# A change to a kernel

A Trainium2 kernel in raw Bass for eight cores. Each change is traced through the code before it is run; then its result is given, and at the end why.

## The inputs

From the reference program:

~~~python
kernel_name = 'mk_seq_postln_d1_jaxref_2048_64ac91'
~~~

The reference program's inputs, by name, type and shape, before any split over the cores:

~~~text
L0_attn_x: float32 [1, 8192, 2048]
L0_attn_Wq: float32 [2048, 2048]
L0_attn_Wk: float32 [2048, 2048]
L0_attn_Wv: float32 [2048, 2048]
L0_attn_Wo: float32 [2048, 2048]
L0_attn_dog_params: float32 [32, 7]
L0_attn_sinks: float32 [32]
L0_ffn_weight: float32 [2048, 2048]
L0_ffn_lora_A: float32 [8, 16, 2048]
L0_ffn_lora_B: float32 [8, 2048, 16]
L0_ffn_router_w: float32 [8, 2048]
~~~

## The kernel

This version passes the check below. Parts that the changes do not touch are left out, as marked.

~~~python
import numpy as np
import contextlib
import collections
import concourse.bass as bass
import concourse.mybir as mybir
from concourse.bass_utils import run_bass_kernel_spmd
F32 = mybir.dt.float32
BF16 = mybir.dt.bfloat16
ALU = mybir.AluOpType
ACT = mybir.ActivationFunctionType
NCORES = 8
DM = 2048
TOWN = 1024
TALL = 1536
NPAIR = 16
NI = 16
BIG = 1.0e30
HUGE = 3.0e38
EPS = 1e-5
SCALE = 64 ** -0.5
SQ2 = float(np.sqrt(2.0))
GW = 768
ENGINE_SEM = {"T": "sT", "V": "sV", "S": "sS", "G": "sG"}
DMA_RING = {"Y": [f"dY{i}" for i in range(12)], "G": [f"dG{i}" for i in range(16)]}
ALL_SEMS = list(ENGINE_SEM.values()) + DMA_RING["Y"] + DMA_RING["G"]
class Plan:
    def __init__(self):
        self.queue = {e: [] for e in "TVSGY"}
        self.value = {s: 0 for s in ALL_SEMS}
        self.waited = {e: {} for e in "TVSGY"}
        self.turn = {"Y": 0, "G": 0}
    def put(self, eng, fn, after=(), mark=False, dma=False):
        after = [t for t in after if t is not None]
        signal = None
        if dma:
            ring = DMA_RING[eng]
            sem = ring[self.turn[eng] % len(ring)]
            self.turn[eng] += 1
            if self.value[sem]:
                after.append((sem, self.value[sem]))
            self.value[sem] += 16
            signal = (sem, 16)
        elif mark:
            sem = ENGINE_SEM[eng]
            self.value[sem] += 1
            signal = (sem, 1)
        waits = []
        for s, v in after:
            if eng == "T" and s == "sT":
                continue
            if self.waited[eng].get(s, 0) < v:
                self.waited[eng][s] = v
                waits.append((s, v))
        self.queue[eng].append((fn, waits, signal))
        return (signal[0], self.value[signal[0]]) if signal else None
    def emit(self, block, sems):
        def runner(items):
            def run(eng):
                for fn, waits, signal in items:
                    for s, v in waits:
                        eng.wait_ge(sems[s], v)
                    ins = fn(eng)
                    if signal is not None:
                        ins.then_inc(sems[signal[0]], signal[1])
            return run
        block.tensor(runner(self.queue["T"]))
# ... lines 67 to 70 left out
class Feed:
    def __init__(self):
        self.work = collections.deque()
        self.debt = 0.0
    def add(self, name, gen):
        self.work.append((name, gen))
    def one(self):
        try:
            self.debt -= next(self.work[0][1])
        except StopIteration:
            self.work.popleft()
    def run(self, cols):
        self.debt += cols
        while self.work and self.debt > 0:
            self.one()
        if not self.work:
            self.debt = 0.0
    def until(self, names):
        while any(name in names for name, _ in self.work):
            self.one()
    def drain(self):
        while self.work:
            self.one()
        self.debt = 0.0
def build_program(nc):
    x_in = nc.dram_tensor("xt", [3 * 128, NI * 512], F32, kind="ExternalInput")
    xr_in = nc.dram_tensor("xr", [TOWN, DM], F32, kind="ExternalInput")
    wq_in = nc.dram_tensor("wq", [NPAIR * 128, NI * 128], F32, kind="ExternalInput")
    wk_in = nc.dram_tensor("wk", [NPAIR * 128, NI * 128], F32, kind="ExternalInput")
    wv_in = nc.dram_tensor("wv", [8 * 128, NI * 256], F32, kind="ExternalInput")
    wo_in = nc.dram_tensor("wo", [4 * 128, NI * 512], F32, kind="ExternalInput")
    wt_in = nc.dram_tensor("wt", [4 * 128, NI * 512], F32, kind="ExternalInput")
    ar_in = nc.dram_tensor("ar", [128, NI * 136], F32, kind="ExternalInput")
    bt_in = nc.dram_tensor("bt", [128, DM], F32, kind="ExternalInput")
    dog_in = nc.dram_tensor("dog", [32, 8], F32, kind="ExternalInput")
    snk_in = nc.dram_tensor("snk", [128, 32], F32, kind="ExternalInput")
    cid_in = nc.dram_tensor("cid", [32, 4], F32, kind="ExternalInput")
    y_out = nc.dram_tensor("y", [TOWN, DM], F32, kind="ExternalOutput")
    g_dram = nc.dram_tensor("gscr", [2 * 32, GW], F32, kind="Internal")
    NB = 106400
    sb = nc.alloc_sbuf_tensor("sb", [128, NB], BF16)
    sf = sb.bitcast(F32)
    NF = NB // 2
    top = [0]
    def take(n):
        off = top[0]
        top[0] += (n + 15) // 16 * 16
        assert top[0] <= NB, top[0]
        return off
    XT = [take(8192) for _ in range(3)]
    AT = take(16384)
    WO0 = take(8192)
    LATE0 = top[0]
    WK, WQ = [0, 0], [0, 0]
    WK[0], WQ[0] = take(2048), take(2048)
    WK[1], WQ[1] = take(2048), take(2048)
    WV = [take(4096) for _ in range(2)]
    LATE1 = top[0]
    KT = [take(1536) for _ in range(2)]
    QT = [take(1024) for _ in range(2)]
    VS = [take(3072) for _ in range(2)]
    PB = [[take(642) for _ in range(3)], [take(642) for _ in range(6)]]
    PT = [[take(2560) for _ in range(2)] for _ in range(2)]
    BI = [[take(2 * 642) for _ in range(2)] for _ in range(2)]
    HB = [[take(2 * 512) for _ in range(2)] for _ in range(2)]
    SX = [take(2 * 642) for _ in range(2)]
    LATE2 = top[0]
    IDB = take(128)
    NSK = take(2 * 32)
    STA = [take(2 * 8) for _ in range(4)]
    LNS = [take(2 * 32) for _ in range(8)]
    DGP = SX[1]
    SETUP = PT[0][0]
    WO = [WO0] + XT
    R1 = [WV[0], WK[0], WV[1], WK[1]] + [LATE1 + 4096 * t for t in range(4)]
    WT = [LATE1 + 16384, WO0, XT[0], XT[1]]
    ART = LATE1 + 16384 + 8192
    BTT = ART + 2176
    YB = [BTT + 2048, BTT + 4096]
    SCX = [YB[1] + 2048 + 128 * k for k in range(4)]
    SCT = [SCX[3] + 128 + 128 * k for k in range(8)]
    RTS = [SCT[7] + 128 + 128 * k for k in range(2)]
    assert LATE0 + 16384 <= LATE1 and RTS[1] + 128 <= LATE2
    def b(off, *dims, row=0, rows=128):
        return bass.AP(sb, row * NB + off, [[NB, rows]] + [list(d) for d in dims])
    def f(off, *dims, row=0, rows=128):
        return bass.AP(sf, row * NF + off // 2, [[NF, rows]] + [list(d) for d in dims])
    ctx = contextlib.ExitStack()
    psP = [ctx.enter_context(nc.psum_tensor(f"psP{i}", [128, 512], F32)) for i in range(3)]
    psT = ctx.enter_context(nc.psum_tensor("psT", [128, 1024], BF16))
    psS = [ctx.enter_context(nc.psum_tensor(f"psS{i}", [128, 1024], F32)) for i in range(2)]
    sems = {s: ctx.enter_context(nc.semaphore(s)) for s in ALL_SEMS}
    def p(t, off, *dims, row=0, rows=128):
        pitch = 1024 if t is psT or t is psS[0] or t is psS[1] else 512
        return bass.AP(t, row * pitch + off, [[pitch, rows]] + [list(d) for d in dims])
    plan = Plan()
    put = plan.put
    def load_cast(dst, src, row0, cols, width, after=(), c0=0):
        return put("G", lambda g: g.dma_start(
            out=b(dst, [1, width]),
            in_=bass.AP(src, row0 * cols + c0, [[cols, 128], [1, width]])),
            after=after, dma=True)
    wk_tok, wq_tok, wv_tok = {}, {}, {}
    wk_done, wq_done, wv_done = {}, {}, {}
    x_tok = [[None] * 4 for _ in range(3)]
    def load_wk(pr):
        wk_tok[pr] = [load_cast(WK[pr % 2] + 512 * j, wk_in, pr * 128, NI * 128, 512,
                                after=[wk_done.get(pr - 2)], c0=512 * j) for j in range(4)]
    def load_wq(pr):
        wq_tok[pr] = [load_cast(WQ[pr % 2] + 512 * j, wq_in, pr * 128, NI * 128, 512,
                                after=[wq_done.get(pr - 2)], c0=512 * j) for j in range(4)]
    def load_wv(g):
        wv_tok[g] = [load_cast(WV[g % 2] + 512 * j, wv_in, g * 128, NI * 256, 512,
                               after=[wv_done.get(g - 2)], c0=512 * j) for j in range(8)]
    def load_x(blk):
        for q in range(4):
            x_tok[blk][q] = load_cast(XT[blk] + q * 2048, x_in, blk * 128, NI * 512, 2048,
                                      c0=q * 2048)
# ... lines 189 to 195 left out
    def fill_zero(g):
        regs["zero"] = g.alloc_register("fillzero")
        return g.reg_mov(regs["zero"], 0.0)
# ... lines 199 to 202 left out
        base=0, channel_multiplier=1), after=[t_i0], mark=True)
    DST, TA, TB, GG, GH = [SETUP + 2 * GW * k for k in range(5)]
# ... lines 205 to 215 left out
    def col(k, n=1, step=1):
        return f(DGP + 2 * k, [step, n], rows=32)
    def vop(fn, *after):
        return put("V", fn, after=after, mark=True)
    def sop(fn, *after):
        return put("S", fn, after=after, mark=True)
    t_neg = vop(lambda v: v.tensor_scalar_mul(f(NSK, [1, 32]), f(NSK, [1, 32]), -1.0), t_snk)
# ... lines 223 to 231 left out
    tl = sop(lambda s: s.activation(lz, dz, ACT.Ln), t)
# ... lines 233 to 247 left out
    t_fl = vop(lambda v: v.tensor_scalar(flg, col(8), 0.0, BIG, ALU.is_equal, ALU.mult), t_cid)
    def row(off, c0=0, n=GW):
        return f(off + 2 * c0, [1, n], rows=32)
    t1 = sop(lambda s: s.activation(row(TA), row(DST), ACT.Square, bias=col(26),
                                    scale=col(24)), t_dst, t_ab)
    t1 = sop(lambda s: s.activation(row(TA), row(TA), ACT.Exp, scale=-1.0), t1)
    t2 = sop(lambda s: s.activation(row(TB), row(DST), ACT.Square, bias=col(27),
                                    scale=col(25)), t_dst, t_ab)
    t2 = sop(lambda s: s.activation(row(TB), row(TB), ACT.Exp, scale=-1.0), t2)
# ... lines 257 to 263 left out
    t_g = [put("Y", lambda y, k=k: y.dma_start(
        out=bass.AP(g_dram, k * 32 * GW, [[GW, 32], [1, GW]]), in_=row([GG, GH][k])),
        after=[t_gh], dma=True) for k in range(2)]
    t_pz = [vop(lambda v, k=k: v.memset(p(psS[k], 192 + 640, [1, 1]), 0.0)) for k in range(2)]
    bias_tok, halo_tok = {}, {}
    ttr_last, ttr_halo_last, sink_tok = {}, {}, {}
    def load_bias(pr, gate=None):
        for hh in range(2):
            h = 2 * pr + hh
            sink_tok[pr, hh] = put("S", lambda s, h=h, pr=pr, hh=hh: s.activation(
                f(BI[pr % 2][hh] + 2 * 640, [1, 1]), f(NSK + 2 * h, [1, 1]), ACT.Copy),
                after=[t_neg, ttr_last.get(pr - 2)], mark=True)
            bias_tok[pr, hh] = put("Y", lambda y, h=h, pr=pr, hh=hh: y.dma_start(
                out=f(BI[pr % 2][hh], [1, 640]),
                in_=bass.AP(g_dram, h * GW, [[1, 128], [1, 640]])),
                after=[t_g[0], ttr_last.get(pr - 2), gate], dma=True)
            halo_tok[pr, hh] = put("Y", lambda y, h=h, pr=pr, hh=hh: y.dma_start(
                out=f(HB[pr % 2][hh], [1, 512]),
                in_=bass.AP(g_dram, (32 + h) * GW, [[1, 128], [1, 512]])),
                after=[t_g[1], ttr_halo_last.get(pr - 2), gate], dma=True)
    load_bias(0)
    banks = list(psP)
    bank_free = dict.fromkeys(range(3))
    bank_ready = collections.deque(range(3))
    def next_bank():
        k = bank_ready.popleft()
        return k, banks[k]
    def release(k, tok):
        bank_free[k] = tok
        bank_ready.append(k)
        return tok
    def bank_ap(bank, *dims, rows=128):
        tens, off = bank if isinstance(bank, tuple) else (bank, 0)
        return p(tens, off, *dims, rows=rows)
    k_tok, q_tok, v_tok = {}, {}, {}
    s_last, pv_last = {}, {}
    def k_group(pr, blk):
        k, bank = next_bank()
        for i in range(NI):
            tok = put("T", lambda t, i=i: t.matmul(
                bank_ap(bank, [1, 512]), b(WK[pr % 2] + i * 128, [1, 128]),
                b(XT[blk] + i * 512, [1, 512]), start=(i == 0), stop=(i == NI - 1)),
                after=[wk_tok[pr][i // 4], x_tok[blk][i // 4], bank_free[k]], mark=(i == NI - 1))
            yield 512
        wk_done[pr] = tok
        k_tok[pr, blk] = release(k, put("S", lambda s: s.activation(
            b(KT[pr % 2] + blk * 512, [1, 512]), bank_ap(bank, [1, 512]), ACT.Copy),
            after=[tok, s_last.get(pr - 2)], mark=True))
    def q_group(pr, blk):
        k, bank = next_bank()
        for i in range(NI):
            tok = put("T", lambda t, i=i: t.matmul(
                bank_ap(bank, [1, 512]), b(WQ[pr % 2] + i * 128, [1, 128]),
                b(XT[blk + 1] + i * 512, [1, 512]), start=(i == 0), stop=(i == NI - 1)),
                after=[wq_tok[pr][i // 4], x_tok[blk + 1][i // 4], bank_free[k]],
                mark=(i == NI - 1))
            yield 512
        wq_done[pr] = tok
        q_tok[pr, blk] = release(k, put("S", lambda s: s.activation(
            b(QT[pr % 2] + blk * 512 + 127, [128, 4], [-1, 128]),
            bank_ap(bank, [128, 4], [1, 128]), ACT.Copy,
            scale=-SCALE), after=[tok, s_last.get(pr - 2)], mark=True))
    def v_group(g, tile):
        k, bank = next_bank()
        blk, part = tile // 4, tile % 4
        for i in range(NI):
            tok = put("T", lambda t, i=i: t.matmul(
                bank_ap(bank, [1, 256]), b(XT[blk] + i * 512 + part * 128, [1, 128]),
                b(WV[g % 2] + i * 256, [1, 256]), start=(i == 0), stop=(i == NI - 1)),
                after=[wv_tok[g][i // 2], x_tok[blk][i // 4], bank_free[k]], mark=(i == NI - 1))
            yield 256
        wv_done[g] = tok
        v_tok[g, tile] = release(k, put("S", lambda s: s.activation(
            b(VS[g % 2] + tile * 256, [1, 256]), bank_ap(bank, [1, 256]), ACT.Copy),
            after=[tok, pv_last.get(2 * g - 3)], mark=True))
    steps = [(pr, n, c) for pr in range(NPAIR) for n in range(2) for c in range(4)]
    s_tok, e_tok, norm_tok, tr_tok = {}, {}, {}, {}
    at_tok = {}
    def scores(u):
        pr, n, c = steps[u]
        tile = n * 4 + c
        for part in range(2):
            for hh in range(2):
                c0, w = 320 * part, 320
                s_tok[u, hh] = put("T", lambda t, hh=hh, c0=c0, w=w: t.matmul(
                    p(psS[hh], 192 + c0, [1, w]),
                    b(QT[pr % 2] + tile * 128, [1, 128], row=64 * hh, rows=64),
                    b(KT[pr % 2] + tile * 128 + c0, [1, w], row=64 * hh, rows=64),
                    start=True, stop=True, tile_position=(64 * hh, 0)),
                    after=[k_tok[pr, n], k_tok[pr, n + 1], q_tok[pr, n], t_pz[hh],
                           ttr_tok.get((u - 1, hh))], mark=(part == 1))
        s_last[pr] = s_tok[u, 1]
    def bias_min(u, hh):
        pr, n, c = steps[u]
        st = STA[u % 4]
        sx = SX[hh]
        halo = (4 - c) * 128 if n == 0 else 0
        first = None
        if halo:
            first = put("V", lambda v: v.tensor_tensor_reduce(
                out=f(sx, [1, halo]), in0=p(psS[hh], 192, [1, halo]),
                in1=f(HB[pr % 2][hh], [1, halo]), scale=1.0, scalar=HUGE,
                op0=ALU.add, op1=ALU.min, accum_out=f(st + 4 * hh, [1, 1])),
                after=[s_tok[u, hh], halo_tok[pr, hh], e_tok.get((u - 1, hh))], mark=True)
            ttr_halo_last[pr] = first
        init = f(st + 4 * hh, [1, 1]) if halo else HUGE
        ttr_last[pr] = ttr_tok[u, hh] = put("V", lambda v: v.tensor_tensor_reduce(
            out=f(sx + 2 * halo, [1, 641 - halo]), in0=p(psS[hh], 192 + halo, [1, 641 - halo]),
            in1=f(BI[pr % 2][hh] + 2 * halo, [1, 641 - halo]), scale=1.0, scalar=init,
            op0=ALU.add, op1=ALU.min, accum_out=f(st + 4 * hh + 2, [1, 1])),
            after=[s_tok[u, hh], bias_tok[pr, hh], sink_tok[pr, hh], first,
                   e_tok.get((u - 1, hh))], mark=True)
    ttr_tok = {}
    def pslot(u, hh):
        return PB[hh][u % (3, 6)[hh]]
    def by_dma(u, hh):
        return hh == 1 and 0 < steps[u][0] < 15
    def exponent(u, hh):
        st = STA[u % 4]
        e_tok[u, hh] = put("S", lambda s: s.activation(
            b(pslot(u, hh), [1, 641]), f(SX[hh], [1, 641]), ACT.Exp,
            bias=f(st + 4 * hh + 2, [1, 1]), scale=-1.0,
            accum_out=f(st + 8 + 2 * hh, [1, 1])),
            after=[ttr_tok[u, hh], tr_tok.get((u - (3, 6)[hh], hh))], mark=True)
    def normalise(u):
        st = STA[u % 4]
        rec = put("V", lambda v: v.reciprocal(f(st + 12, [1, 2]), f(st + 8, [1, 2])),
                  after=[e_tok[u, 0], e_tok[u, 1]], mark=True)
        for hh in range(2):
            pb = pslot(u, hh)
            norm_tok[u, hh] = put("V", lambda v, hh=hh, pb=pb: v.tensor_scalar_mul(
                b(pb, [1, 640]), b(pb, [1, 640]), f(st + 12 + 2 * hh, [1, 1])),
                after=[rec, e_tok[u, hh]], mark=True)
            if by_dma(u, hh):
                pr, n, c = steps[u]
                pt_tok[u, hh] = tr_tok[u, hh] = put("Y", lambda y, hh=hh, pb=pb, n=n, c=c:
                    y.dma_start_transpose(out=b(PT[n][hh] + c * 640, [128, 5], [1, 128]),
                                          in_=b(pb, [1, 640])),
                    after=[norm_tok[u, hh], pv_last.get((pr - 1, n))], dma=True)
    def transpose(u, hh):
        for k in range(5):
            tr_tok[u, hh] = put("T", lambda t, k=k: t.transpose(
                p(psT, k * 128, [1, 128]), b(pslot(u, hh) + k * 128, [1, 128]),
                b(IDB, [1, 128])), after=[norm_tok[u, hh], psT_free[0], t_id],
                mark=(k == 4))
    psT_free = [None]
    pt_tok = {}
    def unload(u, hh):
        pr, n, c = steps[u]
        dst = b(PT[n][hh] + c * 640, [1, 640])
        src = p(psT, 0, [1, 640])
        after = [tr_tok[u, hh], pv_last.get((pr - 1, n))]
        if hh == 1:
            tok = put("V", lambda v: v.tensor_copy(dst, src), after=after, mark=True)
        else:
            tok = put("S", lambda s: s.activation(dst, src, ACT.Copy), after=after, mark=True)
        pt_tok[u, hh] = psT_free[0] = tok
    def pv(pr, n):
        g = pr // 2
        u = pr * 8 + n * 4
        k, bank = next_bank()
        ready = [pt_tok[u + c, hh] for c in range(4) for hh in range(2)]
        for kb in (3, 4, 2, 5, 1, 6, 0, 7):
            c0, c1 = max(0, kb - 4), min(3, kb)
            for hh in range(2):
                tok = put("T", lambda t, hh=hh, kb=kb, c0=c0, c1=c1: t.matmul(
                    p(bank, c0 * 128, [1, (c1 - c0 + 1) * 128], row=64 * hh, rows=64),
                    b(VS[g % 2] + (n * 4 + kb) * 256 + ((2 * pr + hh) % 4) * 64, [1, 64]),
                    b(PT[n][hh] + c0 * 640 + (kb - c0) * 128, [512, c1 - c0 + 1], [1, 128]),
                    start=(kb == 3), stop=(kb == 7), tile_position=(0, 64 * hh)),
                    after=ready + [v_tok[g, n * 4 + kb], bank_free[k]], mark=(kb == 7))
        pv_last[pr, n] = tok
        if n == 1:
            pv_last[pr] = tok
        at_tok[pr, n] = release(k, put("V", lambda v: v.tensor_copy(
            b(AT + pr * 1024 + n * 512, [1, 512]), p(bank, 0, [1, 512])),
            after=[tok], mark=True))
    wo_tok, wt_tok = {}, {}
    wo_done = {}
    r_tok = {}
    ln_tok = {}
    stat_tok = {}
    def wo_mm(t, oc, i, k, bank, first, last):
        return put("T", lambda e: e.matmul(
            bank_ap(bank, [1, 512]), b(AT + i * 1024 + t * 128, [1, 128]),
            b(WO[oc] + i * 512, [1, 512]), start=first, stop=last),
            after=[wo_tok[oc][i], at_tok[i, t // 4], bank_free[k]], mark=last)
    def wo_group(t, oc, i0=0, i1=NI):
        k, bank = next_bank()
        for i in range(i0, i1):
            tok = wo_mm(t, oc, i, k, bank, i == i0, i == i1 - 1)
            yield 512
        wo_done[oc] = tok
        add_chunk(t, oc, k, bank, tok, 0, i1 == NI)
        if i1 == NI:
            left[t] -= 1
            if not left[t]:
                norm1(t)
    left = [4] * 8
    def add_chunk(t, oc, k, bank, tok, which, whole=True):
        rc = R1[t] + oc * 1024
        r = release(k, put("V", lambda v: v.tensor_tensor(
# ... lines 466 to 470 left out
        stat_tok[t] = put("V", lambda v: v.bn_stats(
            f(LNS[t] + 12 * oc, [1, 6]), f(rc, [1, 512])), after=[r], mark=True)
    def ln_scales(t, which):
        ls = LNS[t]
        a = put("V", lambda v: v.bn_aggr(f(ls + 48, [1, 2]), f(ls, [1, 24])),
                after=[stat_tok[t]], mark=True)
        e = put("V", lambda v: v.tensor_scalar_add(f(ls + 52, [1, 1]), f(ls + 50, [1, 1]), EPS),
                after=[a], mark=True)
# ... lines 479 to 483 left out
    def norm1(t):
        ls = LNS[t]
        rs = ln_scales(t, 0)
        ln_tok[t] = r_tok[t] = put("V", lambda v: v.tensor_scalar(
            f(R1[t], [1, DM]), f(R1[t], [1, DM]), f(ls + 48, [1, 1]), f(ls + 56, [1, 1]),
            ALU.subtract, ALU.mult), after=[rs, stat_tok[t]], mark=True)
        if t in (4, 5):
            y_cast(t)
    def y_cast(t):
        yb_tok[t] = put("S", lambda s: s.activation(b(YB[t % 2], [1, DM]), f(R1[t], [1, DM]),
                                                    ACT.Copy),
                        after=[ln_tok[t], yb_free[t % 2], late_tok[0]], mark=True)
    yt_tok = {}
    def y_transpose(t, half):
        for k in range(8):
            tok = put("T", lambda e, k=k: e.transpose(
# ... lines 500 to 510 left out
    def router(t):
        k, bank = next_bank()
        for i in range(NI):
            tok = put("T", lambda e, i=i: e.matmul(
                bank_ap(bank, [1, 136]), b(AT + i * 1024 + t * 128, [1, 128]),
                b(ART + i * 136, [1, 136]), start=(i == 0), stop=(i == NI - 1)),
                after=[art_tok[0], yt_tok[t], bank_free[k]], mark=(i == NI - 1))
        rs = RTS[t % 2]
        tens, off = bank if isinstance(bank, tuple) else (bank, 0)
        lg, mx, rep, mr, ex, wd = (f(rs + 16 * j, [1, 8]) for j in range(6))
        nm, dn = f(rs + 96, [1, 1]), f(rs + 98, [1, 1])
        w1 = vop(lambda v: v.tensor_copy(lg, p(tens, off, [1, 8])), tok, scx_tok.get(t - 2))
        w2 = vop(lambda v: v.max(out=mx, in_=lg), w1)
        w3 = vop(lambda v: v.tensor_copy(f(rs + 32, [1, 2]), f(rs + 16, [1, 2])), w2, t_rep[t % 2])
# ... lines 525 to 537 left out
    def scx_transpose(t):
        tok = put("T", lambda e: e.transpose(
            p(psT, 0, [1, 128]), b(SCX[t % 4], [1, 128]), b(IDB, [1, 128])),
            after=[scx_tok[t], psT_free[0], t_id], mark=True)
        scx_free[t % 4] = tok
        sct_tok[t] = psT_free[0] = put("S", lambda s: s.activation(
            b(SCT[t], [1, 128]), p(psT, 0, [1, 128]), ACT.Copy), after=[tok], mark=True)
    def ffn_main(t, oc):
        k, bank = next_bank()
# ... lines 547 to 551 left out
        return k, bank
    def ffn_low(t, oc, k, bank):
        tok = put("T", lambda e: e.matmul(
            bank_ap(bank, [1, 512]), b(SCT[t], [1, 128]), b(BTT + oc * 512, [1, 512]),
            start=False, stop=True), after=[sct_tok[t], btt_tok[0]], mark=True)
        add_chunk(t, oc, k, bank, tok, 1)
        if oc == 3:
            norm2(t)
    out_tok = []
    def norm2(t):
# ... lines 562 to 565 left out
            shift = put("V", lambda v: v.scalar_tensor_tensor(
                out=f(ls + 58, [1, 1]), in0=f(ls + 48, [1, 1]), scalar=-1.0,
                in1=f(ls + 56, [1, 1]), op0=ALU.mult, op1=ALU.mult), after=[rs], mark=True)
        for half in range(2):
# ... lines 570 to 575 left out
                tok = put("V", lambda v, half=half: v.tensor_scalar(
                    f(R1[t] + half * 2048, [1, 1024]), f(R1[t] + half * 2048, [1, 1024]),
                    f(ls + 48, [1, 1]), f(ls + 56, [1, 1]), ALU.subtract, ALU.mult),
                    after=[rs, stat_tok[t]], mark=True)
            out_tok.append(put("Y", lambda y, half=half: y.dma_start(
                out=bass.AP(y_out, t * 128 * DM + half * 1024, [[DM, 128], [1, 1024]]),
                in_=f(R1[t] + half * 2048, [1, 1024])), after=[tok], dma=True))
    feed = Feed()
    def k_or_q(kind, pr, blk):
        feed.add((kind, pr, blk), (k_group if kind == "k" else q_group)(pr, blk))
    def v_tiles(g, tiles):
        for tl in tiles:
            feed.add(("v", g, tl), v_group(g, tl))
    late_tok = [None]
    art_tok, btt_tok = [None], [None]
    t_rep = [None, None]
    def load_r(t, eng, after):
        r_tok[t] = put(eng, lambda e: e.dma_start(
            out=f(R1[t], [1, DM]),
            in_=bass.AP(xr_in, t * 128 * DM, [[DM, 128], [1, DM]])), after=after, dma=True)
    def load_wo(oc, after=()):
        wo_tok[oc] = [load_cast(WO[oc] + 512 * j, wo_in, oc * 128, NI * 512, 512, after=after,
                                c0=512 * j) for j in range(16)]
    def in_turn(*gens):
        live = list(gens)
        while live:
            for gen in list(live):
                for _ in range(4):
                    if next(gen, None) is None:
                        live.remove(gen)
                        break
            yield 0
    feed.add("start", in_turn(k_group(0, 0), k_group(1, 0)))
    v_tiles(0, range(4))
    feed.add("start", in_turn(k_group(0, 1), q_group(0, 0), k_group(1, 1)))
    feed.drain()
    def window_work(pr):
        if pr == 0:
            v_tiles(0, range(4, 8))
        k_or_q("k", pr, 2)
        k_or_q("q", pr, 1)
        if pr and pr % 2 == 0:
            v_tiles(pr // 2, range(6, 8))
        if pr + 1 < NPAIR:
            if pr:
                k_or_q("k", pr + 1, 0)
                k_or_q("k", pr + 1, 1)
            k_or_q("q", pr + 1, 0)
        if pr % 2 == 0:
            v_tiles(pr // 2, range(8, 12))
        elif pr // 2 + 1 < 8:
            v_tiles(pr // 2 + 1, range(6))
        if pr == 15:
            for t, oc in EARLY:
                feed.add(("w", t, oc), wo_group(t, oc, 0, NI - 1))
    EARLY = [(0, 0), (1, 0), (2, 0), (0, 1)]
    LATER = [(3, 0), (1, 1), (2, 1), (3, 1)]
    pending_pv = collections.deque()
    def pv_due(u):
        if pending_pv and u >= pending_pv[0][0]:
            _, pr, n = pending_pv.popleft()
            feed.until([("v", pr // 2, tl) for tl in range(4 * n, 4 * n + 8)])
            pv(pr, n)
            if pr == 15 and n == 0:
                for (t, oc), (t2, oc2) in zip(LATER, EARLY):
                    feed.add(("w", t, oc), wo_group(t, oc))
                    feed.add(("w", t2, oc2), wo_group(t2, oc2, NI - 1, NI))
                for oc in (2, 3):
                    for t in range(4):
                        feed.add(("w", t, oc), wo_group(t, oc))
    U = len(steps) - 1
    for u, (pr, n, c) in enumerate(steps):
        if n == 0 and c == 0:
            feed.until([("k", pr, 0), ("k", pr, 1), ("q", pr, 0)])
            window_work(pr)
            quota = (57344 if pr == 0 else 65536) / 8
        if n == 1 and c == 0:
            feed.until([("k", pr, 2), ("q", pr, 1)])
            if pr + 2 < NPAIR:
                load_wk(pr + 2)
                load_wq(pr + 2)
            if pr == 14:
                load_r(1, "G", [wk_done[14], wq_done[14]])
            if pr == 15:
                load_r(3, "G", [wk_done[15], wq_done[15]])
                load_wo(3, [wk_done[15], wq_done[15], wv_done[7]])
        scores(u)
        if u > 1:
            transpose(u - 2, 0)
            unload(u - 2, 0)
        bias_min(u, 0)
        bias_min(u, 1)
        feed.run(quota * 0.25)
        exponent(u, 0)
        feed.run(quota * 0.2)
        if u > 1 and not by_dma(u - 2, 1):
            transpose(u - 2, 1)
            unload(u - 2, 1)
        exponent(u, 1)
        if u:
            normalise(u - 1)
        if c == 3:
            pending_pv.append((u + (5 if by_dma(u, 1) else 3), pr, n))
        pv_due(u)
        feed.run(quota * 0.55)
        if n == 0 and c == 0 and pr + 1 < NPAIR:
            load_bias(pr + 1, x_tok[2][3] if pr == 0 else None)
        if n == 0 and c == 2 and pr % 2 == 1:
            if pr // 2 + 2 < 8:
                load_wv(pr // 2 + 2)
            if pr == 13:
                load_r(0, "G", [wv_done[6]])
            if pr == 15:
                load_r(2, "G", [wv_done[7]])
        if n == 1 and c == 3:
            if pr == 2:
                load_wo(0)
            if pr == 14:
                feed.until([("k", 15, 0), ("k", 15, 1), ("q", 15, 0)])
                load_wo(1, [wk_done[15], wv_done[7]])
                load_wo(2, [wq_done[15], wv_done[7]])
    normalise(U)
    for u in (U - 1, U):
        for hh in range(2):
            transpose(u, hh)
            unload(u, hh)
            feed.run(4096)
    pv_due(U + 3)
    late = [pv_last[15], at_tok[15, 1], e_tok[U, 0], e_tok[U, 1]]
    for t in range(4, 8):
        load_r(t, "Y", late)
# ... lines 707 to 709 left out
    late_tok[0] = at_tok[15, 1]
    for k in range(2):
        t_rep[k] = vop(lambda v, k=k: v.memset(f(RTS[k] + 32, [1, 8]), HUGE), *late)
    for i in range(4):
        banks.append((psS[i // 2], 512 * (i % 2)))
        release(3 + i, ttr_tok[U, i // 2])
    feed.drain()
    y_cast(0)
    y_cast(1)
    idx = 0
    for oc in range(4):
# ... lines 721 to 739 left out
    for oc in range(1, 4):
# ... lines 741 to 751 left out
        for oc in range(4):
            ffn_low(t, oc, *ffn_main(t, oc))
    def finish_all(y):
        ins = None
        for s in DMA_RING["Y"]:
            if plan.value[s]:
                ins = y.wait_ge(sems[s], plan.value[s])
        return ins
# ... lines 760 to 764 left out
def kernel(L0_attn_x, L0_attn_Wq, L0_attn_Wk, L0_attn_Wv, L0_attn_Wo,
# ... lines 766 to 768 left out
    x = np.asarray(L0_attn_x, dtype=f32).reshape(8192, DM)
    def cols(w, width):
        w = np.asarray(w, dtype=f32)
        n = w.shape[1] // width
        return np.ascontiguousarray(
            w.reshape(NI, 128, n, width).transpose(2, 1, 0, 3).reshape(n * 128, NI * width))
# ... lines 775 to 791 left out
    def flip(a):
        return np.ascontiguousarray(a.reshape(-1, 128, DM)[:, ::-1]).reshape(-1, DM)
# ... lines 794 to 796 left out
        halo = x[c * TOWN - 512:c * TOWN] if c else np.zeros((512, DM), f32)
# ... lines 798 to 808 left out
~~~

## The check

Each version is built for the chip and then run in the instruction-level simulator with its race detector on. The run must end, and the outputs must be finite and agree with the reference within bounds. A version can fail by a data race, a semaphore race, a deadlock, NaN or inf, wrong values, a read of memory that it has not written, or a refusal by the build. The simulator fills memory that was never written with NaN and refuses most reads of bytes that still belong to an earlier tile.

## Change 1, to the kernel above

~~~diff
--- before.py
+++ after.py
@@ -20,6 +20,8 @@
 SCALE = 64 ** -0.5
 SQ2 = float(np.sqrt(2.0))
 GW = 768
+PBN = (2, 7)
+T0, T1 = 128, 768
 ENGINE_SEM = {"T": "sT", "V": "sV", "S": "sS", "G": "sG"}
 DMA_RING = {"Y": [f"dY{i}" for i in range(12)], "G": [f"dG{i}" for i in range(16)]}
 ALL_SEMS = list(ENGINE_SEM.values()) + DMA_RING["Y"] + DMA_RING["G"]
@@ -71,27 +73,22 @@
 class Feed:
     def __init__(self):
         self.work = collections.deque()
-        self.debt = 0.0
-    def add(self, name, gen):
-        self.work.append((name, gen))
-    def one(self):
-        try:
-            self.debt -= next(self.work[0][1])
-        except StopIteration:
-            self.work.popleft()
-    def run(self, cols):
-        self.debt += cols
-        while self.work and self.debt > 0:
-            self.one()
-        if not self.work:
-            self.debt = 0.0
-    def until(self, names):
-        while any(name in names for name, _ in self.work):
-            self.one()
+        self.live = None
+    def add(self, unit):
+        self.work.append(unit)
+    def begin(self, bank=None):
+        self.live = self.work.popleft()(bank) if self.work else None
+    def run(self, cols=None):
+        while self.live is not None and (cols is None or cols > 0):
+            done = next(self.live, None)
+            if done is None:
+                self.live = None
+            elif cols is not None:
+                cols -= done
     def drain(self):
         while self.work:
-            self.one()
-        self.debt = 0.0
+            self.begin()
+            self.run()
 def build_program(nc):
     x_in = nc.dram_tensor("xt", [3 * 128, NI * 512], F32, kind="ExternalInput")
     xr_in = nc.dram_tensor("xr", [TOWN, DM], F32, kind="ExternalInput")
@@ -129,9 +126,9 @@
     KT = [take(1536) for _ in range(2)]
     QT = [take(1024) for _ in range(2)]
     VS = [take(3072) for _ in range(2)]
-    PB = [[take(642) for _ in range(3)], [take(642) for _ in range(6)]]
+    PB = [[take(642) for _ in range(PBN[0])], [take(642) for _ in range(PBN[1])]]
     PT = [[take(2560) for _ in range(2)] for _ in range(2)]
-    BI = [[take(2 * 642) for _ in range(2)] for _ in range(2)]
+    BI = [[take(2 * 640) for _ in range(2)] for _ in range(2)]
     HB = [[take(2 * 512) for _ in range(2)] for _ in range(2)]
     SX = [take(2 * 642) for _ in range(2)]
     LATE2 = top[0]
@@ -156,12 +153,13 @@
     def f(off, *dims, row=0, rows=128):
         return bass.AP(sf, row * NF + off // 2, [[NF, rows]] + [list(d) for d in dims])
     ctx = contextlib.ExitStack()
-    psP = [ctx.enter_context(nc.psum_tensor(f"psP{i}", [128, 512], F32)) for i in range(3)]
-    psT = ctx.enter_context(nc.psum_tensor("psT", [128, 1024], BF16))
-    psS = [ctx.enter_context(nc.psum_tensor(f"psS{i}", [128, 1024], F32)) for i in range(2)]
+    psP = ctx.enter_context(nc.psum_tensor("psP", [128, 512], F32))
+    psV = ctx.enter_context(nc.psum_tensor("psT", [128, 512], F32))
+    psT = psV.bitcast(BF16)
+    psS = [ctx.enter_context(nc.psum_tensor(f"psS{i}", [128, 1536], F32)) for i in range(2)]
     sems = {s: ctx.enter_context(nc.semaphore(s)) for s in ALL_SEMS}
     def p(t, off, *dims, row=0, rows=128):
-        pitch = 1024 if t is psT or t is psS[0] or t is psS[1] else 512
+        pitch = 1024 if t is psT else 1536 if t is psS[0] or t is psS[1] else 512
         return bass.AP(t, row * pitch + off, [[pitch, rows]] + [list(d) for d in dims])
     plan = Plan()
     put = plan.put
@@ -264,15 +262,11 @@
     t_g = [put("Y", lambda y, k=k: y.dma_start(
         out=bass.AP(g_dram, k * 32 * GW, [[GW, 32], [1, GW]]), in_=row([GG, GH][k])),
         after=[t_gh], dma=True) for k in range(2)]
-    t_pz = [vop(lambda v, k=k: v.memset(p(psS[k], 192 + 640, [1, 1]), 0.0)) for k in range(2)]
     bias_tok, halo_tok = {}, {}
     ttr_last, ttr_halo_last, sink_tok = {}, {}, {}
     def load_bias(pr, gate=None):
         for hh in range(2):
             h = 2 * pr + hh
-            sink_tok[pr, hh] = put("S", lambda s, h=h, pr=pr, hh=hh: s.activation(
-                f(BI[pr % 2][hh] + 2 * 640, [1, 1]), f(NSK + 2 * h, [1, 1]), ACT.Copy),
-                after=[t_neg, ttr_last.get(pr - 2)], mark=True)
             bias_tok[pr, hh] = put("Y", lambda y, h=h, pr=pr, hh=hh: y.dma_start(
                 out=f(BI[pr % 2][hh], [1, 640]),
                 in_=bass.AP(g_dram, h * GW, [[1, 128], [1, 640]])),
@@ -282,23 +276,25 @@
                 in_=bass.AP(g_dram, (32 + h) * GW, [[1, 128], [1, 512]])),
                 after=[t_g[1], ttr_halo_last.get(pr - 2), gate], dma=True)
     load_bias(0)
-    banks = list(psP)
-    bank_free = dict.fromkeys(range(3))
-    bank_ready = collections.deque(range(3))
-    def next_bank():
-        k = bank_ready.popleft()
+    banks = [(psP, 0)] + [(psS[i // 3], 512 * (i % 3)) for i in range(6)]
+    bank_free = dict.fromkeys(range(7))
+    bank_ready = collections.deque(range(7))
+    def next_bank(k=None):
+        if k is None:
+            k = bank_ready.popleft()
+        else:
+            bank_ready.remove(k)
         return k, banks[k]
     def release(k, tok):
         bank_free[k] = tok
         bank_ready.append(k)
         return tok
     def bank_ap(bank, *dims, rows=128):
-        tens, off = bank if isinstance(bank, tuple) else (bank, 0)
-        return p(tens, off, *dims, rows=rows)
+        return p(bank[0], bank[1], *dims, rows=rows)
     k_tok, q_tok, v_tok = {}, {}, {}
     s_last, pv_last = {}, {}
-    def k_group(pr, blk):
-        k, bank = next_bank()
+    def k_group(pr, blk, k=None):
+        k, bank = next_bank(k)
         for i in range(NI):
             tok = put("T", lambda t, i=i: t.matmul(
                 bank_ap(bank, [1, 512]), b(WK[pr % 2] + i * 128, [1, 128]),
@@ -309,8 +305,8 @@
         k_tok[pr, blk] = release(k, put("S", lambda s: s.activation(
             b(KT[pr % 2] + blk * 512, [1, 512]), bank_ap(bank, [1, 512]), ACT.Copy),
             after=[tok, s_last.get(pr - 2)], mark=True))
-    def q_group(pr, blk):
-        k, bank = next_bank()
+    def q_group(pr, blk, k=None):
+        k, bank = next_bank(k)
         for i in range(NI):
             tok = put("T", lambda t, i=i: t.matmul(
                 bank_ap(bank, [1, 512]), b(WQ[pr % 2] + i * 128, [1, 128]),
@@ -323,68 +319,88 @@
             b(QT[pr % 2] + blk * 512 + 127, [128, 4], [-1, 128]),
             bank_ap(bank, [128, 4], [1, 128]), ACT.Copy,
             scale=-SCALE), after=[tok, s_last.get(pr - 2)], mark=True))
-    def v_group(g, tile):
-        k, bank = next_bank()
-        blk, part = tile // 4, tile % 4
-        for i in range(NI):
-            tok = put("T", lambda t, i=i: t.matmul(
-                bank_ap(bank, [1, 256]), b(XT[blk] + i * 512 + part * 128, [1, 128]),
-                b(WV[g % 2] + i * 256, [1, 256]), start=(i == 0), stop=(i == NI - 1)),
-                after=[wv_tok[g][i // 2], x_tok[blk][i // 4], bank_free[k]], mark=(i == NI - 1))
-            yield 256
+    def v_group(g, tile, k=None):
+        k, bank = next_bank(k)
+        tens, off = bank
+        for half in range(2):
+            blk, part = (tile + half) // 4, (tile + half) % 4
+            for i in range(NI):
+                tok = put("T", lambda t, i=i, half=half, blk=blk, part=part: t.matmul(
+                    p(tens, off + 256 * half, [1, 256]),
+                    b(XT[blk] + i * 512 + part * 128, [1, 128]),
+                    b(WV[g % 2] + i * 256, [1, 256]), start=(i == 0), stop=(i == NI - 1)),
+                    after=[wv_tok[g][i // 2], x_tok[blk][i // 4], bank_free[k]],
+                    mark=(half == 1 and i == NI - 1))
+                yield 256
         wv_done[g] = tok
-        v_tok[g, tile] = release(k, put("S", lambda s: s.activation(
-            b(VS[g % 2] + tile * 256, [1, 256]), bank_ap(bank, [1, 256]), ACT.Copy),
+        v_tok[g, tile] = v_tok[g, tile + 1] = release(k, put("S", lambda s: s.activation(
+            b(VS[g % 2] + tile * 256, [1, 512]), bank_ap(bank, [1, 512]), ACT.Copy),
             after=[tok, pv_last.get(2 * g - 3)], mark=True))
     steps = [(pr, n, c) for pr in range(NPAIR) for n in range(2) for c in range(4)]
     s_tok, e_tok, norm_tok, tr_tok = {}, {}, {}, {}
     at_tok = {}
     def scores(u):
         pr, n, c = steps[u]
-        tile = n * 4 + c
-        for part in range(2):
+        free = [bank_free[k] for k in range(1, 7)]
+        after = [k_tok[pr, n], k_tok[pr, n + 1], q_tok[pr, n]]
+        for which, base, c0, w in ((0, T0, 0, 384), (0, T0, 384, 256),
+                                   (1, T1, 0, 256), (1, T1, 256, 384)):
+            tile = n * 4 + c + which
             for hh in range(2):
-                c0, w = 320 * part, 320
-                s_tok[u, hh] = put("T", lambda t, hh=hh, c0=c0, w=w: t.matmul(
-                    p(psS[hh], 192 + c0, [1, w]),
+                bank = 3 * hh + (base + c0) // 512
+                tok = put("T", lambda t, hh=hh, base=base, c0=c0, w=w, tile=tile: t.matmul(
+                    p(psS[hh], base + c0, [1, w]),
                     b(QT[pr % 2] + tile * 128, [1, 128], row=64 * hh, rows=64),
                     b(KT[pr % 2] + tile * 128 + c0, [1, w], row=64 * hh, rows=64),
                     start=True, stop=True, tile_position=(64 * hh, 0)),
-                    after=[k_tok[pr, n], k_tok[pr, n + 1], q_tok[pr, n], t_pz[hh],
-                           ttr_tok.get((u - 1, hh))], mark=(part == 1))
-        s_last[pr] = s_tok[u, 1]
+                    after=after + [free[bank]], mark=(which == 1))
+                if which == 1:
+                    s_tok[u + (c0 > 0), hh] = tok
+        s_last[pr] = s_tok[u + 1, 1]
     def bias_min(u, hh):
         pr, n, c = steps[u]
         st = STA[u % 4]
         sx = SX[hh]
+        h = 2 * pr + hh
+        base = T1 if c % 2 else T0
         halo = (4 - c) * 128 if n == 0 else 0
         first = None
+        init = f(NSK + 2 * h, [1, 1])
         if halo:
-            first = put("V", lambda v: v.tensor_tensor_reduce(
-                out=f(sx, [1, halo]), in0=p(psS[hh], 192, [1, halo]),
-                in1=f(HB[pr % 2][hh], [1, halo]), scale=1.0, scalar=HUGE,
+            first = put("V", lambda v, init=init: v.tensor_tensor_reduce(
+                out=f(sx, [1, halo]), in0=p(psS[hh], base, [1, halo]),
+                in1=f(HB[pr % 2][hh], [1, halo]), scale=1.0, scalar=init,
                 op0=ALU.add, op1=ALU.min, accum_out=f(st + 4 * hh, [1, 1])),
-                after=[s_tok[u, hh], halo_tok[pr, hh], e_tok.get((u - 1, hh))], mark=True)
+                after=[s_tok[u, hh], halo_tok[pr, hh], t_neg, e_tok.get((u - 1, hh))],
+                mark=True)
             ttr_halo_last[pr] = first
-        init = f(st + 4 * hh, [1, 1]) if halo else HUGE
-        ttr_last[pr] = ttr_tok[u, hh] = put("V", lambda v: v.tensor_tensor_reduce(
-            out=f(sx + 2 * halo, [1, 641 - halo]), in0=p(psS[hh], 192 + halo, [1, 641 - halo]),
-            in1=f(BI[pr % 2][hh] + 2 * halo, [1, 641 - halo]), scale=1.0, scalar=init,
+            init = f(st + 4 * hh, [1, 1])
+        tok = put("V", lambda v: v.tensor_tensor_reduce(
+            out=f(sx + 2 * halo, [1, 640 - halo]), in0=p(psS[hh], base + halo, [1, 640 - halo]),
+            in1=f(BI[pr % 2][hh] + 2 * halo, [1, 640 - halo]), scale=1.0, scalar=init,
             op0=ALU.add, op1=ALU.min, accum_out=f(st + 4 * hh + 2, [1, 1])),
-            after=[s_tok[u, hh], bias_tok[pr, hh], sink_tok[pr, hh], first,
-                   e_tok.get((u - 1, hh))], mark=True)
+            after=[s_tok[u, hh], bias_tok[pr, hh], first, t_neg, e_tok.get((u - 1, hh))],
+            mark=True)
+        ttr_last[pr] = ttr_tok[u, hh] = tok
+        for k in ((1, 2) if c % 2 else (0,)):
+            bank_free[1 + 3 * hh + k] = tok
     ttr_tok = {}
     def pslot(u, hh):
-        return PB[hh][u % (3, 6)[hh]]
+        return PB[hh][u % PBN[hh]]
     def by_dma(u, hh):
         return hh == 1 and 0 < steps[u][0] < 15
     def exponent(u, hh):
+        pr, n, c = steps[u]
         st = STA[u % 4]
+        if n == 0 and c == 0:
+            sink_tok[hh] = put("S", lambda s: s.activation(
+                f(SX[hh] + 2 * 640, [1, 1]), f(NSK + 2 * (2 * pr + hh), [1, 1]), ACT.Copy),
+                after=[t_neg, e_tok.get((u - 1, hh))], mark=True)
         e_tok[u, hh] = put("S", lambda s: s.activation(
             b(pslot(u, hh), [1, 641]), f(SX[hh], [1, 641]), ACT.Exp,
             bias=f(st + 4 * hh + 2, [1, 1]), scale=-1.0,
             accum_out=f(st + 8 + 2 * hh, [1, 1])),
-            after=[ttr_tok[u, hh], tr_tok.get((u - (3, 6)[hh], hh))], mark=True)
+            after=[ttr_tok[u, hh], sink_tok[hh], tr_tok.get((u - PBN[hh], hh))], mark=True)
     def normalise(u):
         st = STA[u % 4]
         rec = put("V", lambda v: v.reciprocal(f(st + 12, [1, 2]), f(st + 8, [1, 2])),
@@ -421,23 +437,22 @@
     def pv(pr, n):
         g = pr // 2
         u = pr * 8 + n * 4
-        k, bank = next_bank()
         ready = [pt_tok[u + c, hh] for c in range(4) for hh in range(2)]
         for kb in (3, 4, 2, 5, 1, 6, 0, 7):
             c0, c1 = max(0, kb - 4), min(3, kb)
             for hh in range(2):
                 tok = put("T", lambda t, hh=hh, kb=kb, c0=c0, c1=c1: t.matmul(
-                    p(bank, c0 * 128, [1, (c1 - c0 + 1) * 128], row=64 * hh, rows=64),
+                    p(psV, c0 * 128, [1, (c1 - c0 + 1) * 128], row=64 * hh, rows=64),
                     b(VS[g % 2] + (n * 4 + kb) * 256 + ((2 * pr + hh) % 4) * 64, [1, 64]),
                     b(PT[n][hh] + c0 * 640 + (kb - c0) * 128, [512, c1 - c0 + 1], [1, 128]),
                     start=(kb == 3), stop=(kb == 7), tile_position=(0, 64 * hh)),
-                    after=ready + [v_tok[g, n * 4 + kb], bank_free[k]], mark=(kb == 7))
+                    after=ready + [v_tok[g, n * 4 + kb], psT_free[0]], mark=(kb == 7))
         pv_last[pr, n] = tok
         if n == 1:
             pv_last[pr] = tok
-        at_tok[pr, n] = release(k, put("V", lambda v: v.tensor_copy(
-            b(AT + pr * 1024 + n * 512, [1, 512]), p(bank, 0, [1, 512])),
-            after=[tok], mark=True))
+        at_tok[pr, n] = psT_free[0] = put("V", lambda v: v.tensor_copy(
+            b(AT + pr * 1024 + n * 512, [1, 512]), p(psV, 0, [1, 512])),
+            after=[tok], mark=True)
     wo_tok, wt_tok = {}, {}
     wo_done = {}
     r_tok = {}
@@ -448,8 +463,8 @@
             bank_ap(bank, [1, 512]), b(AT + i * 1024 + t * 128, [1, 128]),
             b(WO[oc] + i * 512, [1, 512]), start=first, stop=last),
             after=[wo_tok[oc][i], at_tok[i, t // 4], bank_free[k]], mark=last)
-    def wo_group(t, oc, i0=0, i1=NI):
-        k, bank = next_bank()
+    def wo_group(t, oc, i0=0, i1=NI, k=None):
+        k, bank = next_bank(k)
         for i in range(i0, i1):
             tok = wo_mm(t, oc, i, k, bank, i == i0, i == i1 - 1)
             yield 512
@@ -516,7 +531,7 @@
                 b(ART + i * 136, [1, 136]), start=(i == 0), stop=(i == NI - 1)),
                 after=[art_tok[0], yt_tok[t], bank_free[k]], mark=(i == NI - 1))
         rs = RTS[t % 2]
-        tens, off = bank if isinstance(bank, tuple) else (bank, 0)
+        tens, off = bank
         lg, mx, rep, mr, ex, wd = (f(rs + 16 * j, [1, 8]) for j in range(6))
         nm, dn = f(rs + 96, [1, 1]), f(rs + 98, [1, 1])
         w1 = vop(lambda v: v.tensor_copy(lg, p(tens, off, [1, 8])), tok, scx_tok.get(t - 2))
@@ -581,11 +596,15 @@
                 out=bass.AP(y_out, t * 128 * DM + half * 1024, [[DM, 128], [1, 1024]]),
                 in_=f(R1[t] + half * 2048, [1, 1024])), after=[tok], dma=True))
     feed = Feed()
-    def k_or_q(kind, pr, blk):
-        feed.add((kind, pr, blk), (k_group if kind == "k" else q_group)(pr, blk))
-    def v_tiles(g, tiles):
+    def k_unit(pr, blk):
+        feed.add(lambda k: k_group(pr, blk, k))
+    def q_unit(pr, blk):
+        feed.add(lambda k: q_group(pr, blk, k))
+    def v_units(g, tiles):
         for tl in tiles:
-            feed.add(("v", g, tl), v_group(g, tl))
+            feed.add(lambda k, tl=tl: v_group(g, tl, k))
+    def wo_unit(t, oc, i0=0, i1=NI):
+        feed.add(lambda k: wo_group(t, oc, i0, i1, k))
     late_tok = [None]
     art_tok, btt_tok = [None], [None]
     t_rep = [None, None]
@@ -605,52 +624,51 @@
                         live.remove(gen)
                         break
             yield 0
-    feed.add("start", in_turn(k_group(0, 0), k_group(1, 0)))
-    v_tiles(0, range(4))
-    feed.add("start", in_turn(k_group(0, 1), q_group(0, 0), k_group(1, 1)))
+    feed.add(lambda k: in_turn(k_group(0, 0), k_group(1, 0)))
+    v_units(0, (0, 2))
+    feed.add(lambda k: in_turn(k_group(0, 1), q_group(0, 0), k_group(1, 1)))
     feed.drain()
+    EARLY = [(0, 0), (1, 0), (2, 0), (0, 1)]
+    LATER = [(3, 0), (1, 1), (2, 1), (3, 1)]
     def window_work(pr):
+        k_unit(pr, 2)
+        q_unit(pr, 1)
         if pr == 0:
-            v_tiles(0, range(4, 8))
-        k_or_q("k", pr, 2)
-        k_or_q("q", pr, 1)
-        if pr and pr % 2 == 0:
-            v_tiles(pr // 2, range(6, 8))
-        if pr + 1 < NPAIR:
-            if pr:
-                k_or_q("k", pr + 1, 0)
-                k_or_q("k", pr + 1, 1)
-            k_or_q("q", pr + 1, 0)
-        if pr % 2 == 0:
-            v_tiles(pr // 2, range(8, 12))
-        elif pr // 2 + 1 < 8:
-            v_tiles(pr // 2 + 1, range(6))
+            v_units(0, (4, 6))
+        elif pr % 2 == 0:
+            v_units(pr // 2, (6,))
         if pr == 15:
             for t, oc in EARLY:
-                feed.add(("w", t, oc), wo_group(t, oc, 0, NI - 1))
-    EARLY = [(0, 0), (1, 0), (2, 0), (0, 1)]
-    LATER = [(3, 0), (1, 1), (2, 1), (3, 1)]
+                wo_unit(t, oc, 0, NI - 1)
+            return
+        if pr:
+            k_unit(pr + 1, 0)
+            k_unit(pr + 1, 1)
+        q_unit(pr + 1, 0)
+        if pr % 2 == 0:
+            v_units(pr // 2, (8, 10))
+        else:
+            v_units(pr // 2 + 1, (0, 2, 4))
     pending_pv = collections.deque()
-    def pv_due(u):
-        if pending_pv and u >= pending_pv[0][0]:
+    def pv_due(m):
+        if pending_pv and m >= pending_pv[0][0]:
             _, pr, n = pending_pv.popleft()
-            feed.until([("v", pr // 2, tl) for tl in range(4 * n, 4 * n + 8)])
             pv(pr, n)
             if pr == 15 and n == 0:
                 for (t, oc), (t2, oc2) in zip(LATER, EARLY):
-                    feed.add(("w", t, oc), wo_group(t, oc))
-                    feed.add(("w", t2, oc2), wo_group(t2, oc2, NI - 1, NI))
+                    wo_unit(t, oc)
+                    wo_unit(t2, oc2, NI - 1, NI)
                 for oc in (2, 3):
                     for t in range(4):
-                        feed.add(("w", t, oc), wo_group(t, oc))
-    U = len(steps) - 1
-    for u, (pr, n, c) in enumerate(steps):
+                        wo_unit(t, oc)
+            return True
+    U = len(steps) - 2
+    for u in range(0, U + 1, 2):
+        pr, n, c = steps[u]
+        m = u // 2
         if n == 0 and c == 0:
-            feed.until([("k", pr, 0), ("k", pr, 1), ("q", pr, 0)])
             window_work(pr)
-            quota = (57344 if pr == 0 else 65536) / 8
         if n == 1 and c == 0:
-            feed.until([("k", pr, 2), ("q", pr, 1)])
             if pr + 2 < NPAIR:
                 load_wk(pr + 2)
                 load_wq(pr + 2)
@@ -660,24 +678,11 @@
                 load_r(3, "G", [wk_done[15], wq_done[15]])
                 load_wo(3, [wk_done[15], wq_done[15], wv_done[7]])
         scores(u)
-        if u > 1:
-            transpose(u - 2, 0)
-            unload(u - 2, 0)
-        bias_min(u, 0)
-        bias_min(u, 1)
-        feed.run(quota * 0.25)
-        exponent(u, 0)
-        feed.run(quota * 0.2)
-        if u > 1 and not by_dma(u - 2, 1):
-            transpose(u - 2, 1)
-            unload(u - 2, 1)
-        exponent(u, 1)
-        if u:
-            normalise(u - 1)
-        if c == 3:
-            pending_pv.append((u + (5 if by_dma(u, 1) else 3), pr, n))
-        pv_due(u)
-        feed.run(quota * 0.55)
+        for w in (u, u + 1):
+            for hh in range(2):
+                bias_min(w, hh)
+                exponent(w, hh)
+            normalise(w)
         if n == 0 and c == 0 and pr + 1 < NPAIR:
             load_bias(pr + 1, x_tok[2][3] if pr == 0 else None)
         if n == 0 and c == 2 and pr % 2 == 1:
@@ -687,20 +692,33 @@
                 load_r(0, "G", [wv_done[6]])
             if pr == 15:
                 load_r(2, "G", [wv_done[7]])
-        if n == 1 and c == 3:
+        if n == 1 and c == 2:
             if pr == 2:
                 load_wo(0)
-            if pr == 14:
-                feed.until([("k", 15, 0), ("k", 15, 1), ("q", 15, 0)])
-                load_wo(1, [wk_done[15], wv_done[7]])
-                load_wo(2, [wq_done[15], wv_done[7]])
-    normalise(U)
-    for u in (U - 1, U):
-        for hh in range(2):
-            transpose(u, hh)
-            unload(u, hh)
-            feed.run(4096)
-    pv_due(U + 3)
+        feed.begin(0)
+        feed.run()
+        feed.begin(6)
+        turns = [(w, hh) for w in (u, u + 1) for hh in range(2) if not by_dma(w, hh)]
+        share = {2: (0.45, 0.35, 0.2), 4: (0.2, 0.25, 0.25, 0.2, 0.1)}[len(turns)]
+        if c == 2:
+            pending_pv.append((m + (2 if by_dma(u, 1) else 1), pr, n))
+        late_turn = None
+        for w, hh in turns:
+            feed.run(8192 * share[turns.index((w, hh))])
+            if (w, hh) == turns[-1] and not (pending_pv and m >= pending_pv[0][0]):
+                feed.run()
+            transpose(w, hh)
+            unload(w, hh)
+        feed.run()
+        pv_due(m)
+        if n == 1 and c == 2 and pr == 14:
+            load_wo(1, [wk_done[15], wv_done[7]])
+            load_wo(2, [wq_done[15], wv_done[7]])
+    for _ in range(3):
+        feed.begin()
+        feed.run()
+    pv_due(m + 1)
+    U += 1
     late = [pv_last[15], at_tok[15, 1], e_tok[U, 0], e_tok[U, 1]]
     for t in range(4, 8):
         load_r(t, "Y", late)
@@ -710,9 +728,6 @@
     late_tok[0] = at_tok[15, 1]
     for k in range(2):
         t_rep[k] = vop(lambda v, k=k: v.memset(f(RTS[k] + 32, [1, 8]), HUGE), *late)
-    for i in range(4):
-        banks.append((psS[i // 2], 512 * (i % 2)))
-        release(3 + i, ttr_tok[U, i // 2])
     feed.drain()
     y_cast(0)
     y_cast(1)
~~~

### Trace

1. The diff, hunk by hunk.
   - Constants `PBN = (2, 7)`, `T0, T1 = 128, 768`.
   - `Feed` loses names and debt. It holds one live unit, begun with a chosen bank.
   - SBUF: PB has 2+7 slots (was 3+6), BI shrinks from 642 to 640 floats.
   - PSUM: `psP` one bank, `psV`/`psT` one bank under two dtypes, `psS` 2 x 1536 floats.
   - `t_pz` and the sink copy into BI are removed. A sink copy into `SX[hh]` column 640 is added in `exponent`.
   - Seven banks in one list, with `next_bank(k)` by number.
   - `v_group` makes two tiles per bank; `scores` makes two tiles per call.
   - `bias_min` seeds from NSK and covers 640 columns. `pv` uses `psV` under `psT_free`.
   - The main loop goes in pairs with fixed feed units; the tail is rewritten.

2. Space. PSUM is 1+1+3+3 = 8 banks, exactly full. In SBUF, PB stays at nine slots and BI drops from 1296 to 1280 elements per slot, so the total falls. The late overlay ends at LATE1+34688. LATE2 is LATE1 + 3072+2048+6144+5904+10240+5120+4096+2592 = LATE1+39216, so `RTS[1] + 128 <= LATE2` holds.

3. Score banks. Tile 0 writes 128..511 (bank 0) and 512..767 (bank 1). Tile 1 writes 768..1023 (bank 1) and 1024..1407 (bank 2). No matmul crosses a bank. Could VectorE read bank 1 while TensorE writes tile 1's part? `s_tok[u + (c0 > 0), hh] = tok` gives tile 0 the token of the 768..1023 matmul, the last write to bank 1. TensorE is then only in bank 2. Matmuls complete in program order, by the Trainium skill's TensorE page, so the token covers both parts of tile 0.

4. Does the second `start=True` in bank 1 spoil the first? It clears bits, not data, and neither part accumulates further. The same holds for `v_group`: half 0 ends its 16 matmuls before half 1 starts, in disjoint columns.

5. Bank release. Even tiles set `bank_free[1+3*hh]`; odd tiles set banks 1 and 2 of that head. `free[bank]` with `bank = 3*hh + (base+c0)//512` gives 0,1,1,2, matching list indices 1..6. The feed unit in bank 6 comes after `bias_min(u+1, 1)`, which set `bank_free[6]`. The generator reads that value at its first `next`, so it waits for the reader. `feed.run()` ends it before the next `scores`, where `bank_free[6]` is the evacuation token. No bank conflict is found.

6. `psV` and `psT` share one bank. Transposes wait `psT_free[0]`; `unload` sets it. `pv` waits it on every matmul and sets it from its copy. All 16 `pv` matmuls are put together, and kb=3 covers all 512 columns with start on each row half, so earlier transposes leave nothing to accumulate onto.

7. The removed zero column. The old code read 641 PSUM columns; the new one reads 640, all written, so no NaN from `t_pz` going. `SX` column 640 is read by `exponent` at `[1, 641]`. Its writer is `sink_tok[hh]`, put for u=0, 8, 16, ... after `e_tok(u-1)`, and `exponent` waits it. Values: the old minimum took 0 + NSK as a member, the new takes NSK as initial scalar, waiting `t_neg`. A pointer initial was already used for the halo case. DGP lies in `SX[1]`; the shown columns stay near 27, far from 640, and V's overwrite waits the halo and bias DMAs, which follow `t_g`.

8. PB slots. Head 0, u=2: slot 0, waits `tr_tok[0,0]`, put in the pair before. Head 1, u=7: slot 0, waits `tr_tok[0,1]`; later ones wait the DMA token. STA has four entries: `exponent(u)` waits `ttr_tok[u]`, which follows `reciprocal(u-4)` on V and through its signal orders that read first.

9. Feed counts; m = u/2, two units each.
   - pr=0: k2,q1 | v4,v6 | q(1,0),v8 | v10, none.
   - pr=1: k2,q1 | k(2,0),k(2,1) | q(2,0),v0 | v2,v4.
   - pr=2: k2,q1 | v6,k(3,0) | k(3,1),q(3,0) | v8,v10.
   - pr=15: k2,q1 | two EARLY | two EARLY | then LATER units.

   Scores at m=4pr+2 find k2 and q1; scores at 4pr+4 find the next pair's k and q.

10. Is `v_tok` present at each `pv`? pv(0,0) runs at m=2 with tiles 0..7, pv(0,1) at m=4 with tiles to 11. pv(2,0) runs at m=11, where v6 came at m=9; pv(2,1) at m=13. pv(15,0) runs at m=62, and pv(15,1) by `pv_due(m + 1)` = 64. One pop per m suffices: 61 takes (14,1), 62 takes (15,0).

11. Are PT writes gated on an existing token? `pv_last[(pr-1, 0)]` is set at m=4pr-1, before normalise at 4pr, for pr >= 2; for pr = 1 it is set at m=2. `pv_last[(pr-1, 1)]` is set at 4pr+1, before 4pr+2, for pr >= 2; for pr = 1 it is set at m=4. Both `.get` calls therefore return a token. VS for g is rewritten from m=8g-2, and `pv_last[2g-3]` exists at 8g-7.

12. Weight reuse. `load_wk(pr+2)` at 4pr+2 follows k2 and q1 at 4pr. `load_wv(g)` at 8g-11 follows v10 of g-2 at 8g-13. `load_wo(1)` and `load_wo(2)` come after the feed of m=59, when q(15,0), k(15,1) and v10 are all put. `load_wo(3)` at m=62 follows k(15,2) and q(15,1) at m=60.

13. Output units. `EARLY` at m=61 needs `at_tok[14,0]` (m=59), `wo_tok[1]` (m=59) and `r_tok[2]` (m=61): present. wo(3,0) at m=63 has `r_tok[3]` and `wo_tok[3]` from m=62. LATER units are added only after `at_tok[15,0]`.

14. Deadlock? Each wait names a token already put, so plan order is a valid order for all queues. `bank_ready.remove(0)` and `remove(6)` find them, since every loop unit is finished before the next begin. `release` inside `add_chunk` is kept, though that body is partly left out.

15. Tail. U becomes 127 before `late`, so `e_tok[U]` is the last. PB's DMA readers are covered through `ready` in `pv`. `banks` already has seven entries, equal to the old 3+4, so the late code has as many. `router` unpacks tuples. Lines of `ffn_main` and `y_transpose` are left out; nothing printed contradicts them.

16. Weighing. No printed line gives a failure. The riskiest new access is the feed unit in bank 6, shared with head 1's second tile. It is closed by `bank_free[1 + 3 * hh + k] = tok` in one direction and `after + [free[bank]]` in the other. The remaining doubt is the PSUM bitcast and the hidden lines. The forecast is a pass.

Verdict before the run: it passes the check (chance of passing: 87 in 100).

### Result

The version passed the check.

## Why change 1 passed

A near version failed with a data race:

~~~text
RaceCondition: Single-core race (core 0)
READ(sb) without proper synchronization with prior op WRITE(sb) that updates dY1 to 48, but this READ only waited on dY1 >= 32. The prior op is SDMA packets on HWDGE queue of SP (qSPDynamicHW) engines 0,1,2,3,4,5,6,7,8,9,10,11,12,13,14,15 (#25 on engine 0).
Prior Instruction I-10972 :  SP DmaTransposeAnt out=[dt.bfloat16@sb_set+85264:[[106400, 128], [128, 5], [1, 128]]] in=[dt.bfloat16@sb_set+79424:[[106400, 128], [1, 640]]] tile_src_rows=16 tile_src_cols=128  update:S[dY1]+=16
[cut]
~~~

From that version to this one:

~~~diff
--- before.py
+++ after.py
@@ -702,5 +702,5 @@
         share = {2: (0.45, 0.35, 0.2), 4: (0.2, 0.25, 0.25, 0.2, 0.1)}[len(turns)]
         if c == 2:
-            pending_pv.append((m + (3 if by_dma(u, 1) else 1), pr, n))
+            pending_pv.append((m + (2 if by_dma(u, 1) else 1), pr, n))
         late_turn = None
         for w, hh in turns:
~~~

The easiest place to break is the `PT` buffers. They are indexed `PT[n][hh]`, with no pair index, so pair pr+1 overwrites what `pv(pr, n)` reads. The guard is `pv_last.get((pr - 1, n))`, which gives no wait if that `pv` has not yet been put.

With `pending_pv.append((m + (2 if by_dma(u, 1) else 1), pr, n))`, `pv(pr, 0)` is put at m = 4pr+3 and `pv(pr, 1)` at 4pr+5 for 0 < pr < 15. The next pair's `normalise` calls reach those buffers at 4pr+4 and 4pr+6, so the token exists.

With 3 in place of 2, both `pv` calls move to 4pr+4 and 4pr+6. Within one trip `normalise(w)` comes before `pv_due(m)`, so at c = 0 and 1 `get` returns None and the transpose carries no wait on that `pv`; it still waits on `norm_tok`.

The message fits. Output 85264 is `PT[0][1]` at c = 0. Input 79424 is `PB[1][2]`. At n = 0, c = 0, u = 16 is the first to give slot 2 of 7, hence m = 8 (u = 72 gives it too, but `dY1` is past 48 by then). In the near version `pv(1, 0)` is due at 5 + 3 = 8. The unsynchronised read is therefore likely its matmul, whose only waits on DMA transposes are on pair 1's older ones; the reader is cut from the message. The deciding rule, that a token must be put before it is looked up, comes from the code.

On a chip. No chip run of this version is shown, and a pass in the simulator leaves that open.

The trace in hindsight. The forecast was right. Step 11 decided it: "`pv_last[(pr-1, 0)]` is set at m=4pr-1, before normalise at 4pr", and 4pr+1 before 4pr+2; both recount correctly for pr >= 2, and for pr = 1 the `pv` calls of pair 0 come one trip earlier. The closing step nevertheless named bank 6 as riskiest, not this one-trip margin.

Step 13 is false in "`EARLY` at m=61 needs `at_tok[14,0]` (m=59), `wo_tok[1]` (m=59) and `r_tok[2]`": the units at m=61 are (0, 0) and (1, 0), which use `wo_tok[0]`. Units (2, 0) and (0, 1) run at m=62. The same step credits wo(3,0) with `wo_tok[3]`, but that unit has oc = 0 and uses `wo_tok[0]`. The tokens all exist anyway.

Step 8 is too broad in "later ones wait the DMA token": at u = 8 to 14 head 1 waits on `tr_tok` of u = 1 to 7, which are TensorE transposes because `by_dma` is false for pair 0. DMA tokens are waited on from u = 15 to 126. The guard holds either way.

Steps 14 and 15 leaned on left-out bodies (`add_chunk`, `ffn_main`, `y_transpose`). The pass settles these, and the PSUM bitcast, for the simulator only.

To carry over. When work that reads a reused buffer is deferred in a plan-time schedule, compute the trip at which the reader is put and the trip at which the next writer looks up its token with `.get`. If they fall in one trip, check which call comes first, because a missing token silently becomes no wait.
